# A change to a kernel

A Trainium2 kernel in raw Bass. Each change is traced through the code before it is run; then its result is given, and at the end why.

## The inputs

From the reference program:

~~~python
kernel_name = 'mk_sandwich_d1_jaxref_r8_cf1b76'
~~~

The reference program's inputs, by name, type and shape:

~~~text
L0_attn_x: float32 [16, 256, 256]
L0_attn_W_Q: float32 [16, 256, 128]
L0_attn_W_K: float32 [16, 256, 128]
L0_attn_W_V: float32 [16, 256, 128]
L0_attn_W_O: float32 [16, 128, 256]
L0_attn_b_Q: float32 [16, 128]
L0_attn_b_K: float32 [16, 128]
L0_attn_b_V: float32 [16, 128]
L0_attn_b_O: float32 [256]
L0_ffn_gate_W_packed: int32 [2048, 128]
L0_ffn_gate_scales: float32 [2048, 8]
L0_ffn_up_W_packed: int32 [2048, 128]
L0_ffn_up_scales: float32 [2048, 8]
L0_ffn_down_W_packed: int32 [256, 1024]
L0_ffn_down_scales: float32 [256, 64]
~~~

## The kernel

This version passes the check below. Parts that the changes do not touch are left out, as marked.

~~~python
import concourse.bass as bass
from concourse import mybir
from contextlib import ExitStack
F32 = mybir.dt.float32
F32R = mybir.dt.float32r
I32 = mybir.dt.int32
F16 = mybir.dt.float16
ALU = mybir.AluOpType
ACT = mybir.ActivationFunctionType
P = 128
D = 256
KT = D // P
HEADS = 16
E = 128
SEQ = 256
CHUNK = 512
TT = CHUNK // P
TOKENS = 16 * SEQ
NCH = TOKENS // CHUNK
HG = 4
EPS = 1e-5
MASKED = -100000.0 * float(E) ** 0.5
SCALE = float(E) ** -0.5
MLP = 2048
NT = MLP // P
BLK = 32
PIECES = 3 * NT
GELU_C = 0.7978845608028654
GELU_A = 0.044715
def both(a, b, h):
    return (a, h), (b, h if a == "q" else h + 1)
PAIRS = [both("q", "k", 0), both("q", "k", 1), both("v", "v", 0), both("v", "v", 2),
# ... lines 33 to 39 stand in the diff
def piece_of_step(n):
    c, j = n // HEADS, n % HEADS
    if c and j in W4_SLOTS:
# ... lines 43 to 54 stand in the diff
        self.sem, self.value = sem, value
    def add(self, ins, by=1):
        ins.then_inc(self.sem, by)
        self.value += by
        return self.value
def split_count(kind, h):
    return 1 + [(kind, h) in pair for pair in PAIRS].index(True)
STEPS_ALL = NCH * HEADS
def step_plan(n):
    last = STEPS_ALL - 1
    if n == last:
        return [("gu", 0), ("T", n), ("out", n - 3), ("z", n - 2), ("pT", n - 1), ("gu", 1)]
# ... lines 67 to 72 stand in the diff
    if n > 2:
        plan += [("out", n - 3)]
    if n % HEADS == HEADS - 2:
# ... lines 76 to 85 stand in the diff
        plan = step_plan(n)
        if n > 1 and ("scores", n + 1) in plan:
            plan.remove(("z", n - 2))
            plan.insert(plan.index(("scores", n + 1)) + 1, ("z", n - 2))
        yield from ((n, kind, m) for kind, m in plan)
FULLS = ("q", "k", "v", "z", "xT")
LAST_Z = ("z", STEPS_ALL - 1)
def whole(kind, m):
    return kind == "v" and m % 2 == 1
def full_key(n, kind, m):
    if kind == "xT":
        return (kind, n // HEADS + 1, m)
    if kind == "v":
        return (kind, n // HG, m)
    return (kind, m)
def full_places():
    place = {("xT", 0, 0): 0, ("xT", 0, 1): 1, ("q", 0): 2, ("k", 0): 3}
    gates, late, at = {}, [], len(place)
    for n, kind, m in STEPS:
        if kind == "gu" and m < 2:
            gates[m] = at
            at += 1
        elif kind in FULLS:
            key = full_key(n, kind, m)
            if kind == "z" and n == STEPS_ALL:
                at = place["z", m - 1] + FB
# ... lines 112 to 120 left out
def bank_of(key):
    return PLACE[key] % FB
def nth(key):
    return ORDER[PLACE[key]] + 1
def split(key):
    return SPLITS[PLACE[key]] + 1
def copied(key):
    return COPIES[PLACE[key]] + 1
class Memory:
    def __init__(self, nc, ctx):
        def sb(name, shape, dt=F32):
            return ctx.enter_context(nc.sbuf_tensor(name, shape, dt))
        self.ident = sb("ident", [P, P])
        self.power = sb("power", [P, TT])
# ... lines 135 to 141 left out
        self.w4_all = [big[:, s, :].rearrange("p (n r e) -> p n r e", r=2, e=P) for s in range(2)]
        self.wo_p = [sb(f"wo_{s}", [P, HEADS, D], F32R) for s in ("hi", "lo")]
        self.raw = sb("w_raw", [P, RAW, 2, D])
        self.bias_q = sb("bias_q", [P, HEADS])
        self.bias_k = sb("bias_k", [P, HEADS])
        self.bias_v = sb("bias_v", [P, HEADS])
        self.bias_o = sb("bias_o", [P, D])
        self.x_in = sb("x_in", [P, TT, D])
        self.x_res = sb("x_res", [P, TT, D])
        self.stream = sb("stream", [P, TT, D])
        self.xnT = [sb(f"xnT_{s}", [P, KT, CHUNK], F32R) for s in ("hi", "lo")]
        self.qT = [[sb(f"qT{i}_{s}", [P, 2, P], F32R) for s in ("hi", "lo")] for i in range(2)]
        self.kT = [[sb(f"kT{i}_{s}", [P, CHUNK], F32R) for s in ("hi", "lo")] for i in range(2)]
        self.q_early = [sb(f"q_early{i}", [P, 2, P]) for i in range(2)]
        self.k_early = [sb(f"k_early{i}", [P, 2, P]) for i in range(2)]
        self.v = [sb(f"v_{s}", [P, TT // 2, HG * E], F32R) for s in ("hi", "lo")]
# ... lines 158 to 160 left out
        self.pT = [sb(f"pT_{s}", [P, 2, 2, P], F32R) for s in ("hi", "lo")]
        self.turned = sb("turned", [P, 4, 3, 2, 32])
        self.back = [sb(f"back{i}", [P, 4, 3, 2, 32]) for i in range(2)]
        self.zT = [sb(f"zT_{s}", [P, CHUNK], F32R) for s in ("hi", "lo")]
        self.nmax = [[sb(f"nmax{i}{b}", [P, 2]) for b in range(2)] for i in range(2)]
        self.sums = [sb(f"sums{i}", [P, 4]) for i in range(2)]
        self.rsum = [sb(f"rsum{i}", [P, 4]) for i in range(2)]
# ... lines 168 to 172 left out
        self.stats = sb("stats", [P, TT, 6])
        self.mv = sb("mv", [P, TT, 2])
        self.var_eps = sb("var_eps", [P, TT])
        self.rstd = sb("rstd", [P, TT])
# ... lines 177 to 183 left out
        self.fbank = [bank(f"fbank{i}", [P, 512]) for i in range(FB)]
        self.ubank = [bank(f"ubank{i}", [P, 512]) for i in range(UB)]
        self.obank = [bank(f"obank{i}", [P, 2, D]) for i in range(2)]
        self.gbank = [*(self.fbank[GATES[i] % FB] for i in range(2)), self.fbank[bank_of(LAST_Z)]]
        self.hbank = [self.ubank[(2 * STEPS_ALL - UB + i) % UB] for i in range(3)]
    def parts_of(self, pair):
        (kind, h), _ = pair
# ... lines 191 to 195 left out
class Signals:
    def __init__(self, nc, ctx):
        def sem(name):
            return ctx.enter_context(nc.semaphore(name))
# ... lines 200 to 202 left out
        self.bias = sem("bias_loaded")
        self.const = sem("const_ready")
        self.words = sem("words_loaded")
        self.spread = sem("words_spread")
        self.w4 = sem("w4_dequantised")
        self.w4_hi = sem("w4_hi")
# ... lines 209 to 214 stand in the diff
        self.stored = sem("x1_stored")
        self.var = sem("variance_ready")
        self.rstd = sem("rstd_ready")
        self.xn = sem("xn_ready")
        self.full = sem("full_ready")
        self.hi = sem("full_hi")
        self.lo = sem("full_lo")
        self.late = sem("v_late_copied")
        self.scores = sem("scores_ready")
        self.masked = sem("masked_ready")
        self.exp = sem("exp_ready")
        self.rsum = sem("sums_inverted")
# ... lines 227 to 236 left out
        self.xT = sem("x1nT_ready")
# ... lines 238 to 240 left out
        self.up = sem("up_ready")
        self.sq = sem("square_ready")
        self.arg = sem("tanh_argument_ready")
        self.tanh = sem("tanh_ready")
        self.inter = sem("inter_ready")
        self.iT_hi = sem("inter_hi")
# ... lines 247 to 267 stand in the diff
        return [("down", j)] + ahead
    return ahead + [("down", j)]
MLP_STEPS = [(c, j, kind, m) for c in range(NCH) for j in range(NT) for kind, m in mlp_plan(c, j)]
def slot(n):
    c, m = n // NT, n % NT
    if c == 0 and m < 4:
# ... lines 274 to 305 stand in the diff
        sp.dma_start(mem.words[:], words_v[:, n * P:(n + 1) * P]).then_inc(s.words, 16)
        sp.dma_start(mem.scale[:], scales_v[:, n * P:(n + 1) * P].unsqueeze(1).broadcast_to(
            [P // 16, 16, P])).then_inc(s.words, 16)
    def w4_store(n):
# ... lines 310 to 329 stand in the diff
            bq, bk, bv, bo = biases
# ... lines 331 to 345 stand in the diff
        if done is not None:
# ... lines 347 to 369 stand in the diff
        if c < NCH - 1:
# ... lines 371 to 383 stand in the diff
        if bias is None:
            return act.activation(dst, bank, ACT.Copy)
        return act.activation(dst, bank, ACT.Identity, bias=bias)
    def queries(n, i, bank, bias):
        by_half = bank.rearrange("p (b r e) -> p b r e", r=2, e=P)
        full(n, mem.qT[i][0][:], by_half[:, :, 1, :], bias)
        act.activation(mem.q_early[i][:], by_half[:, :, 0, :], ACT.Identity,
                       bias=bias).then_inc(s.hi, 1)
    def keys(n, i, bank, bias):
        by_half = bank.rearrange("p (b r e) -> p b r e", r=2, e=P)
        full(n, mem.kT[i][0][:], bank, bias)
        act.activation(mem.k_early[i][:], by_half[:, :, 0, :], ACT.Identity,
                       bias=bias).then_inc(s.hi, 1)
    def exps(u, i, b):
        act.wait_ge(s.masked, u + 1)
        pr, nmax, sums = mem.probs[b], mem.nmax[i][b], mem.sums[i][:, 2 * b:2 * b + 2]
        act.activation(pr[:, 0:P], pr[:, 0:P], ACT.Exp, bias=nmax[:, 0:1],
                       scale=-1.0, accum_out=sums[:, 0:1])
        act.activation(pr[:, P:384], pr[:, P:384], ACT.Exp, bias=nmax[:, 1:2],
                       scale=-1.0, accum_out=sums[:, 1:2]).then_inc(s.exp, 1)
    def w4_hi(n):
        act.wait_ge(s.w4, n + 1)
        if n:
            act.wait_ge(s.w4_stored, n * 32)
        act.activation(mem.w4_hi[:], mem.w4[:], ACT.Copy).then_inc(s.w4_hi, 1)
# ... lines 409 to 414 left out
                       scale=GELU_C * GELU_A).then_inc(s.tanh, 1)
    def inter_hi(n, j):
        act.wait_ge(s.inter, n + 1)
        act.activation(mem.iT[j % 4][0], mem.act_v[j % 2], ACT.Copy).then_inc(s.iT_hi, 1)
    def weights_hi(n):
# ... lines 420 to 435 stand in the diff
            key = full_key(n, kind, m)
            count, bank = nth(key), mem.fbank[bank_of(key)][:]
            if kind == "q":
                queries(count, h % 2, bank, mem.bias_q[:, h:h + 1])
            elif kind == "k":
                keys(count, h % 2, bank, mem.bias_k[:, h:h + 1])
                for pair in pairs_of_step(n):
                    weights_hi(pair)
# ... lines 444 to 446 left out
            elif whole(kind, m):
                full(count, mem.v_late[:, m // 2, :], bank).then_inc(s.late, 1)
            elif kind == "v":
                full(count, mem.v[0][:, m // 2, :], bank).then_inc(s.hi, 1)
            elif kind == "z":
                full(count, mem.zT[0][:], bank, mem.bias_v[:, h:h + 1]).then_inc(s.hi, 1)
            else:
                full(count, mem.xnT[0][:, m, :], bank).then_inc(s.hi, 1)
        elif kind == "pT":
            act.wait_ge(s.back, 64 * (m + 1))
            act.activation(mem.pT[0][:].rearrange("p u b (a j) -> p (u b) a j", j=32),
                           mem.back[m % 2][:, :, 0:2].rearrange("p a u b j -> p (u b) a j"),
                           ACT.Copy).then_inc(s.pT_hi, 1)
        elif kind == "scores":
            for b in range(2):
                exps(2 * m + b, h % 2, b)
        elif kind == "gu":
            square(m, m)
            if m:
                inter_hi(m - 1, m - 1)
            tanh(m, m)
    act.wait_ge(s.w4_stored, PIECES * 32)
    act.wait_ge(s.words, PIECES * 32)
    for c, j, kind, m in MLP_STEPS:
        n = c * NT + m
        if kind == "xT":
            for kt in range(KT):
                act.wait_ge(s.xT, c * KT + kt + 1)
                act.activation(mem.xnT[0][:, kt, :], (mem.gbank, mem.hbank)[kt][0][:],
                               ACT.Copy).then_inc(s.xT_hi, 1)
        elif kind == "gu":
# ... lines 478 to 486 stand in the diff
                ins = act.activation(mem.stream[:, 2 * i:2 * i + 2, :], mem.obank[i][:], ACT.Copy)
            ins.then_inc(s.down_used, 1)
def tensor_program(nc, pe, mem, s):
    def three(out, a, b, start, stop, skip=False):
        nc.tensor.matmul(out, a[0], b[0], start=start, stop=False, skip_group_check=skip)
        nc.tensor.matmul(out, a[0], b[1], start=False, stop=False, skip_group_check=skip)
        return nc.tensor.matmul(out, a[1], b[0], start=False, stop=stop, skip_group_check=skip)
    def bank_free(place):
        before = place - FB
        if before in COPIES:
            pe.wait_ge(s.late, COPIES[before] + 1)
        elif before >= 0:
            pe.wait_ge(s.lo, SPLITS[before] + 1)
    def project(bank, h, which):
        for kt in range(KT):
            last = three(bank[:], [p[:, h, which, kt, :] for p in mem.wqk_p],
                         [p[:, kt, :] for p in mem.xnT], kt == 0, kt == KT - 1)
        last.then_inc(s.full, 1)
    def transpose_x(src, kt, bank):
        for t in range(TT):
            last = nc.tensor.transpose(bank[:, t * P:(t + 1) * P], src[:, t, kt:D:KT], mem.ident[:])
        return last
    def scores(u, i, b):
        bank, o = mem.ubank[u % UB], b * SEQ
        nc.tensor.matmul(bank[:, 0:P], mem.q_early[i][:, b, :], mem.k_early[i][:, b, :],
                         start=True, stop=True)
        three(bank[:, P:384], [p[:, b, :] for p in mem.qT[i]],
              [p[:, o:o + SEQ] for p in mem.kT[i]], True, True).then_inc(s.scores, 1)
# ... lines 515 to 540 stand in the diff
            key = full_key(n, kind, m)
            bank = mem.fbank[bank_of(key)]
            bank_free(PLACE[key])
        if kind in ("q", "k"):
            if kind == "q" and m < HEADS:
                pe.wait_ge(s.w_split, split_count("k", m))
            if kind == "q" and h == 0:
                pe.wait_ge(s.lo, split(("xT", m // HEADS, KT - 1)))
# ... lines 549 to 555 stand in the diff
            if m == 0 and c == 0:
                pe.wait_ge(s.w_split, split_count("v", first + HG - 1))
            for kt in range(KT):
                last = three(bank[:].rearrange("p (h e) -> p h e", h=HG),
                             [p[:, kt, m * P:(m + 1) * P] for p in mem.xnT],
                             [p[:, first:first + HG, kt, :] for p in mem.wv_p],
                             kt == 0, kt == KT - 1)
            last.then_inc(s.full, 1)
        elif kind == "scores":
            pe.wait_ge(s.lo, split(("k", m)))
            for b in range(2):
# ... lines 567 to 569 left out
                scores(u, h % 2, b)
        elif kind == "z":
            if m % HG == 0:
                pe.wait_ge(s.lo, split(("v", m // HG, TT - 2)))
                pe.wait_ge(s.late, copied(("v", m // HG, TT - 1)))
            e0 = (m % HG) * E
# ... lines 576 to 584 left out
            last.then_inc(s.full, 1)
        elif kind == "out":
            pe.wait_ge(s.lo, split(("z", m)))
            if h == 0 and m:
                pe.wait_ge(s.out_used, m // HEADS)
            if m < HEADS:
                pe.wait_ge(s.w_split, split_count("o", m))
            for t in range(TT):
                last = three(mem.obank[t // 2][:, t % 2, :],
                             [p[:, t * P:(t + 1) * P] for p in mem.zT],
                             [p[:, h, :] for p in mem.wo_p],
                             h == 0 and t % 2 == 0, h == HEADS - 1, skip=True)
            if h == HEADS - 1:
                last.then_inc(s.out, 1)
        elif kind == "gu":
            if m == 0:
                pe.wait_ge(s.lo, split(("xT", NCH, KT - 1)))
            if m < 2:
                bank_free(GATES[m])
                pe.wait_ge(s.masked, 2 * STEPS_ALL - 2 + m)
            else:
                pe.wait_ge(s.inter, before_in_slot(m) + 1)
            gate_up(m)
    for c, j, kind, m in MLP_STEPS:
# ... lines 609 to 615 stand in the diff
            ahead = c * NT + m
            if ahead == 4:
                pe.wait_ge(s.lo, split(LAST_Z))
                pe.wait_ge(s.masked, 2 * STEPS_ALL)
            elif m == NT:
                pe.wait_ge(s.xT_lo, c * KT + KT)
            else:
                pe.wait_ge(s.inter, before_in_slot(ahead) + 1)
            gate_up(ahead)
        else:
            pe.wait_ge(s.iT_hi, n + 1)
            pe.wait_ge(s.iT_lo, n + 1)
            if m == 0:
                pe.wait_ge(s.out_used, NCH)
                if c:
# ... lines 631 to 641 stand in the diff
    xn, x_in, x_res = mem.stream, mem.x_in, mem.x_res
    def after(ins):
        chain.add(ins)
        dve.wait_ge(s.dve, chain.value)
    def full(n, dst, hi, bank, bias=None):
        dve.wait_ge(s.hi, n)
        if bias is None:
            ins = dve.tensor_tensor(dst, bank, hi.bitcast(F32), ALU.subtract)
        else:
            ins = dve.scalar_tensor_tensor(dst, bank, bias, hi.bitcast(F32), ALU.add, ALU.subtract)
        ins.then_inc(s.lo, 1)
    def queries(n, i, bank, bias):
        full(n, mem.qT[i][1][:], mem.qT[i][0][:],
             bank.rearrange("p (b r e) -> p b r e", r=2, e=P)[:, :, 1, :], bias)
    def mask_scores(u, i, b):
        bank, pr, nmax = mem.ubank[u % UB], mem.probs[b], mem.nmax[i][b]
        dve.wait_ge(s.scores, u + 1)
        if u >= 2:
            dve.wait_ge(s.turned, u - 1)
        for lo, hi, part, mask in ((0, P, 0, mem.mask[:, P:SEQ]), (P, 384, 1, mem.mask[:])):
            last = dve.tensor_tensor_reduce(
                out=pr[:, lo:hi], in0=bank[:, lo:hi], in1=mask, scale=-SCALE, scalar=3.0e38,
# ... lines 664 to 671 stand in the diff
        after(last)
    def moments():
        for t in range(TT):
            last = dve.bn_aggr(mem.mv[:, t, :], mem.stats[:, t, :])
        last.then_inc(s.var, 1)
    def standardise(dst, src, t):
        for i in (t, t + 1):
            last = dve.tensor_scalar(dst[:, i, :], src[:, i, :], mem.mv[:, i, 0:1],
                                     mem.rstd[:, i:i + 1], ALU.subtract, ALU.mult)
        return last
    def finish_x1(part, c):
        if part in (0, 1):
            stats_of(xn, 2 * part)
        elif part == 2:
            moments()
        elif part in (3, 4):
            dve.wait_ge(s.rstd, x1_norm(c))
# ... lines 689 to 707 stand in the diff
    def spread(n):
        dve.wait_ge(s.words, n * 32 + 32)
        if n:
            dve.wait_ge(s.w4, n)
        after(dve.tensor_scalar(mem.spread[:], mem.words[:], 0xF0, 12, ALU.bitwise_and,
                                ALU.logical_shift_left))
        after(dve.scalar_tensor_tensor(mem.spread[:], mem.words[:], 0xF, mem.spread[:],
# ... lines 715 to 717 left out
        after(dve.tensor_scalar(mem.spread[:], mem.spread[:], 0x70007, 9, ALU.bitwise_and,
# ... lines 719 to 723 left out
    def extra(c, j, place):
        for part in X1_AT.get((j, place), ()) if c else ():
            finish_x1(part, c)
        for part in NEXT_AT.get((j, place), ()):
            norm_next_x(part, c)
        piece = piece_of_step(c * HEADS + j)
        if piece is not None and place == ("end" if j % HG == 1 else "sum"):
            spread(piece)
    def argument(n, j):
        dve.wait_ge(s.sq, n + 1)
        dve.scalar_tensor_tensor(mem.th[j % 2], mem.th[j % 2], 1.0 / GELU_A,
                                 mem.gbank[slot(n)][:], ALU.add, ALU.mult).then_inc(s.arg, 1)
    def gated(n, j):
        dve.wait_ge(s.tanh, n + 1)
        act_v = mem.act_v[j % 2]
        after(dve.scalar_tensor_tensor(act_v, mem.th[j % 2], 1.0, mem.gbank[slot(n)][:],
                                       ALU.add, ALU.mult))
# ... lines 741 to 765 stand in the diff
            key = full_key(n, kind, m)
            if whole(kind, m):
                if m == TT - 1:
                    extra(c, j, "end")
                continue
            count, bank = split(key), mem.fbank[bank_of(key)][:]
            if kind == "q":
                queries(count, h % 2, bank, mem.bias_q[:, h:h + 1])
            elif kind == "k":
                full(count, mem.kT[h % 2][1][:], mem.kT[h % 2][0][:], bank, mem.bias_k[:, h:h + 1])
            elif kind == "v":
                full(count, mem.v[1][:, m // 2, :], mem.v[0][:, m // 2, :], bank)
            elif kind == "z":
                full(count, mem.zT[1][:], mem.zT[0][:], bank, mem.bias_v[:, h:h + 1])
                if n < STEPS_ALL - 1:
                    invert_sums(n + 1, (n + 1) % 2)
                    extra(c, j, "sum")
            else:
                full(count, mem.xnT[1][:, m, :], mem.xnT[0][:, m, :], bank)
        elif kind == "T":
# ... lines 786 to 803 left out
        elif kind == "out" and m == STEPS_ALL - 4:
            dve.wait_ge(s.turned, 2 * STEPS_ALL)
            gated(0, 0)
        elif kind == "out" and h == HEADS - 1:
            dve.wait_ge(s.out, m // HEADS + 1)
            for i in range(2):
                last = dve.tensor_tensor(xn[:, 2 * i:2 * i + 2, :], mem.obank[i][:],
                                         mem.bias_o[:].unsqueeze(1).broadcast_to([P, 2, D]),
                                         ALU.add)
            last.then_inc(s.out_used, 1)
            dve.wait_ge(s.out_used, m // HEADS + 1)
    y = mem.stream
    def finish_y(part, c):
        if part in (0, 1):
            if c:
                dve.wait_ge(s.down_used, c)
            stats_of(y, 2 * part)
            if part == 1:
                moments()
        elif part in (2, 3):
            dve.wait_ge(s.rstd, y_norm(c))
            after(standardise(y, y, 2 * (part - 2)))
        else:
            t = 2 * (part - 4)
# ... lines 828 to 841 stand in the diff
        elif part in (2, 3):
            dve.wait_ge(s.rstd, y_next_norm(c))
            last = standardise(x_in, x_in, 2 * (part - 2))
            if part == 3:
                last.then_inc(s.xn, 1)
    def between(c, j):
        if j < 6:
            finish_y(j, c)
        elif 7 <= j < 11 and c < NCH - 1:
            norm_next_y(j - 7, c)
    for c, j, kind, m in MLP_STEPS:
        n = c * NT + m
        if kind == "xT":
            for kt in range(KT):
                dve.wait_ge(s.xT_hi, c * KT + kt + 1)
                dve.tensor_tensor(mem.xnT[1][:, kt, :], (mem.gbank, mem.hbank)[kt][0][:],
                                  mem.xnT[0][:, kt, :].bitcast(F32),
                                  ALU.subtract).then_inc(s.xT_lo, 1)
        elif kind == "gu":
            argument(n, m)
            if n >= 2:
                dve.wait_ge(s.iT_lo, n - 1)
            gated(n, m)
            if c == 0 and m < 9:
                for part in ((0, 1) if m == 4 else (m - 3,)):
# ... lines 867 to 874 stand in the diff
    pool.memset(mem.power[:], -0.5).then_inc(s.const, 1)
    pool.wait_ge(s.pool, 2)
    pool.affine_select(out=mem.ident[:], in_=mem.ident[:], compare_op=ALU.not_equal, fill=1.0,
                       base=0, pattern=[[-1, P]], channel_multiplier=1).then_inc(s.const, 1)
    pool.affine_select(out=mem.mask[:, P:SEQ], in_=mem.mask[:, P:SEQ], compare_op=ALU.is_ge,
                       fill=MASKED, base=0, pattern=[[-1, P]],
                       channel_multiplier=1).then_inc(s.const, 1)
    pool.wait_ge(s.const, 3)
    chain = Tally(s.pool, 2)
    def roots(count):
        pool.wait_ge(s.var, count)
# ... lines 886 to 891 stand in the diff
            pool.wait_ge(s.w4_stored, n * 32)
        pair = mem.spread[:].bitcast(F16).rearrange("p (w r) -> p r w", r=2)
        chain.add(pool.tensor_scalar(mem.scale[:], mem.scale[:], 16384.0, 1.0, ALU.mult, ALU.mult))
        pool.wait_ge(s.pool, chain.value)
        for r in range(2):
            last = pool.tensor_tensor(mem.w4[:, r, :], pair[:, r, :], mem.scale[:], ALU.mult)
        last.then_inc(s.w4, 1)
    def w4_lo(n):
        pool.wait_ge(s.w4_hi, n + 1)
# ... lines 901 to 908 stand in the diff
                last = pool.tensor_scalar(pr[:, lo:hi], pr[:, lo:hi], mem.rsum[i][:, at:at + 1],
                                          1.0, ALU.mult, ALU.mult)
            last.then_inc(s.probs, 1)
    def weights_lo(n):
        pool.wait_ge(s.w_hi, n + 1)
# ... lines 914 to 920 stand in the diff
        pool.wait_ge(s.iT_hi, n + 1)
        hi, lo = mem.iT[j % 4]
        pool.tensor_tensor(lo, mem.act_v[j % 2], hi.bitcast(F32),
                           ALU.subtract).then_inc(s.iT_lo, 1)
    for n, kind, m in STEPS:
        c, j = n // HEADS, n % HEADS
        if kind == "T":
# ... lines 928 to 930 left out
            piece = piece_of_step(n - 1) if n else None
            if piece is not None:
                scaled(piece)
                w4_lo(piece)
            if c and j == X1_ROOTS:
                roots(x1_norm(c))
            if j == NEXT_ROOTS:
                roots(next_norm(c))
        elif kind == "pT":
            pool.wait_ge(s.pT_hi, m + 1)
            hi, lo = mem.pT
            pool.tensor_tensor(lo[:].rearrange("p u b (a j) -> p (u b) a j", j=32),
                               mem.back[m % 2][:, :, 0:2].rearrange("p a u b j -> p (u b) a j"),
                               hi[:].bitcast(F32).rearrange("p u b (a j) -> p (u b) a j", j=32),
                               ALU.subtract).then_inc(s.pT_lo, 1)
        elif kind == "gu" and m:
            inter_lo(m - 1, m - 1)
    for c, j, kind, m in MLP_STEPS:
        if kind == "gu":
            inter_lo(c * NT + m - 1, m - 1)
            if j == (2 if c == 0 else 1):
                roots(y_norm(c))
# ... lines 953 to 959 stand in the diff
    x1 = nc.dram_tensor("x1_scratch", (TOKENS, D), F32, kind="Internal").ap()
    x1_v = x1.rearrange("(t p) d -> p t d", p=P)
    w4_v = [nc.dram_tensor(f"w4_{s}_scratch", (P, PIECES, 2, P), F32, kind="Internal").ap()
            for s in ("hi", "lo")]
    turned_v = nc.dram_tensor("turned_scratch", (2, 4, 32, 4, 192), F32, kind="Internal").ap()
    with ExitStack() as ctx:
        mem, s = Memory(nc, ctx), Signals(nc, ctx)
        block = ctx.enter_context(nc.Block())
        @block.sync
        def _(sp):
            load_program(sp, mem, s, x_v, w_pairs, (bq, bk, bv, bo), words, scales, w4_v, x1_v,
                         turned_v, out_v)
# ... lines 972 to 983 left out
def kernel(**inputs):
# ... lines 985 to 991 left out
    for kind in "qkv":
# ... lines 993 to 996 left out
    def columns(kind):
        gate, up = (given[f"ffn_{m}_{kind}"].reshape(q, P, 2, -1).transpose(3, 0, 2, 1)
# ... lines 999 to 1020 left out
~~~

## The check

Each version is built for the chip and then run in the instruction-level simulator with its race detector on. The run must end, and the outputs must be finite and agree with the reference within bounds. A version can fail by a data race, a semaphore race, a deadlock, NaN or inf, wrong values, a read of memory that it has not written, or a refusal by the build. The simulator fills memory that was never written with NaN and refuses most reads of bytes that still belong to an earlier tile.

## Change 1, to the kernel above

~~~diff
--- before.py
+++ after.py
@@ -33,7 +33,7 @@
          both("q", "k", 2), both("q", "k", 3)]
 for h in range(0, HEADS - HG, HG):
     PAIRS += [both("o", "o", h), both("q", "k", h + 4), both("q", "k", h + 5), both("o", "o", h + 2),
-              both("v", "v", h + 4), both("v", "v", h + 6), both("q", "k", h + 6),
+              both("q", "k", h + 6), both("v", "v", h + 4), both("v", "v", h + 6),
               both("q", "k", h + 7)]
 PAIRS += [both("o", "o", HEADS - HG), both("o", "o", HEADS - 2)]
 FIRST_PAIRS = 4
@@ -43,12 +43,15 @@
         piece = (c - 1) * len(W4_SLOTS) + W4_SLOTS.index(j)
         return piece if piece < PIECES else None
     return None
+def w4_place(unit):
+    q, r = unit // 3, unit % 3
+    return 4 * q + 2 * r if r < 2 else 2 * NT + 2 * q
 def pairs_of_step(n):
     first = FIRST_PAIRS + 2 * n
     return range(first, min(first + 2, len(PAIRS)))
 RAW = 2
 FB, UB = 3, 3
-W4_SLOTS = [1, 3, 5, 7, 9, 11, 13]
+W4_SLOTS = [1, 3, 5, 7, 9, 11, 13, 15]
 X1_ROOTS, NEXT_ROOTS = 6, 13
 class Tally:
     def __init__(self, sem, value=0):
@@ -67,6 +70,9 @@
     if n == last + 1:
         return [("out", n - 3), ("z", n - 2), ("pT", n - 1), ("gu", 2), ("out", n - 2),
                 ("z", n - 1), ("gu", 3), ("out", n - 1)]
+    values = [("v", t) for t in range(TT)]
+    if n == 0:
+        return [("q", 1), ("k", 1), ("scores", 0), *values, ("T", 0), ("scores", 1)]
     plan = [("q", n + 1), ("k", n + 1), ("T", n)]
     if n % HEADS == HEADS - 2:
         plan += [("xT", 0)]
@@ -76,10 +82,8 @@
         plan += [("xT", 1)]
     if n > 1:
         plan += [("z", n - 2)]
-    if n > 0:
-        plan += [("pT", n - 1)]
-    values = [("v", t) for t in range(TT)] if n % HG == 1 else []
-    return plan + (values + [("scores", n + 1)] if n == 1 else [("scores", n + 1)] + values)
+    plan += [("pT", n - 1), ("scores", n + 1)]
+    return plan + values if n > 1 and n % HG == 1 else plan
 STEPS = [(n, kind, m) for n in range(STEPS_ALL + 1) for kind, m in step_plan(n)]
 def vector_steps():
     for n in range(STEPS_ALL + 1):
@@ -209,6 +213,10 @@
         self.w4_lo = sem("w4_lo")
         self.w4_stored = sem("w4_stored")
         self.w4_all = [sem(f"w4_loaded{q}") for q in range(NT // 2)]
+        self.first_x = [sem(f"first_x_loaded{t}") for t in range(TT)]
+        self.first_xn = sem("first_xn_ready")
+        self.first_xT = sem("first_half_xT_ready")
+        self.first_hi = sem("first_half_xT_hi")
         self.x = sem("x_loaded")
         self.xres = sem("x_res_loaded")
         self.res_used = sem("residual_added")
@@ -247,21 +255,25 @@
         self.iT_lo = sem("inter_lo")
         self.down = sem("down_ready")
         self.down_used = sem("down_evacuated")
+        self.last_down = sem("last_down_ready")
+        self.last_y = sem("last_y_ready")
         self.y = sem("y_ready")
         self.yres = sem("y_res_loaded")
         self.y_stored = sem("y_stored")
 def x1_norm(c):
-    return 2 * c + 1
+    return 2 * c + 2
 def next_norm(c):
-    return 2 * c + 2
+    return 2 * c + 3
 def y_norm(c):
-    return 2 * NCH + 2 * c + (1 if c < NCH else 0)
+    return 2 * NCH + 2 * c + (2 if c < NCH else 1)
 def y_next_norm(c):
-    return 2 * NCH + 2 * c + 2
+    return 2 * NCH + 2 * c + 3
 def mlp_plan(c, j):
     ahead = [("gu", j + 2)] if c < NCH - 1 or j + 2 < NT else []
-    if c == 0 and j < 2:
-        ahead = []
+    if c == 0 and j < 3:
+        ahead = [("gu", 4)] if j == 0 else []
+    if c == NCH - 1 and j >= NT - 4:
+        ahead = [("gu", NT - 2), ("gu", NT - 1)] if j == NT - 4 else []
     if j == NT - 3:
         return ahead + ([("xT", 0)] if c < NCH - 1 else []) + [("down", j)]
     if j == NT - 2:
@@ -274,32 +286,49 @@
         return m % 2
     if c == 0:
         return (m - 2) % 3 if m < NT - 2 else m - NT + 3
+    if n == NCH * NT - 1:
+        return 0
     return 1 if m == NT - 1 else m % 3
 def before_in_slot(n):
     return next((i for i in range(n - 1, -1, -1) if slot(i) == slot(n)), None)
 def load_program(sp, mem, s, x_v, w_pairs, biases, words_v, scales_v, w4_v, x1_v, turned_v, out_v):
+    half = TT // 2
     def chunk(view, c):
         return view[:, c * TT:(c + 1) * TT, :]
-    def load_w4(q):
-        last = (6 * q + 5) // 2
-        sp.wait_ge(s.full, nth(("k", (NCH - 1) * HEADS + min(last, HEADS - 1))))
-        if last >= HEADS:
-            sp.wait_ge(s.full, nth(("v", STEPS_ALL // HG - 1, TT - 1)))
-        sp.wait_ge(s.w4_stored, 32 * (6 * q + 6))
+    def part_of(view, c, i):
+        return view[:, c * TT + i * half:c * TT + (i + 1) * half, :]
+    def load_w4(unit):
+        q, r = unit // 3, unit % 3
+        if r < 2:
+            sp.wait_ge(s.full, nth(("k", (NCH - 1) * HEADS + 2 * q + r)))
+        else:
+            sp.wait_ge(s.full, nth(("v", (NCH - 1) * (HEADS // HG) + (2 * q + 1) // HG, TT - 1)))
+        sp.wait_ge(s.w4_stored, 32 * PIECES)
+        at = w4_place(unit)
         for part in range(2):
-            sp.dma_start(mem.w4_all[part][:, 6 * q:6 * q + 6].bitcast(F32),
-                         w4_v[part][:, 6 * q:6 * q + 6]).then_inc(s.w4_all[q], 16)
+            sp.dma_start(mem.w4_all[part][:, at:at + 2].bitcast(F32),
+                         w4_v[part][:, 2 * unit:2 * unit + 2]).then_inc(s.w4_all[q], 16)
     def load_pair(n):
         if n >= RAW:
             sp.wait_ge(s.w_split, n - RAW + 1)
         sp.dma_start(mem.raw[:, n % RAW], w_pairs[n]).then_inc(s.w[n % RAW], 16)
-    def next_x(c, src):
-        sp.wait_ge(s.xn, c + 1)
-        sp.dma_start(mem.x_in[:], src).then_inc(s.x, 16)
-    def finish(c):
-        sp.wait_ge(s.res_used, c * 2)
-        sp.dma_start(chunk(x1_v, c - 1), mem.stream[:]).then_inc(s.stored, 16)
-        sp.dma_start(mem.x_res[:], chunk(x_v, c)).then_inc(s.xres, 16)
+    def next_x(c, i):
+        if c:
+            sp.wait_ge(s.xn, c)
+        else:
+            sp.wait_ge(s.first_xn, TT)
+        if c == NCH - 1:
+            sp.wait_ge(s.stored, 32 * (NCH - 2))
+        src = part_of(x_v, c + 1, i) if c < NCH - 1 else part_of(x1_v, 0, i)
+        sp.dma_start(mem.x_in[:, i * half:(i + 1) * half], src).then_inc(s.x, 16)
+    def store_x1(c, i):
+        sp.wait_ge(s.res_used, (c - 1) * 2 + i + 1)
+        sp.dma_start(part_of(x1_v, c - 1, i),
+                     mem.stream[:, i * half:(i + 1) * half]).then_inc(s.stored, 16)
+    def load_res(c, i):
+        if c:
+            sp.wait_ge(s.res_used, c * 2)
+        sp.dma_start(mem.x_res[:, i * half:(i + 1) * half], part_of(x_v, c, i)).then_inc(s.xres, 16)
     def w4_load(n):
         if n:
             sp.wait_ge(s.w4, n)
@@ -310,20 +339,23 @@
         sp.wait_ge(s.w4_lo, n + 1)
         for part, src in enumerate((mem.w4_hi[:].bitcast(F32), mem.w4[:])):
             sp.dma_start(w4_v[part][:, n:n + 1], src.unsqueeze(1)).then_inc(s.w4_stored, 16)
-    def send_around(n):
+    def send(n):
         i = n % 2
         sp.wait_ge(s.turned, 2 * n + 2)
         if n >= 2:
             sp.wait_ge(s.back, 64 * (n - 1))
         sp.dma_start(turned_v[i].rearrange("a i k c -> (a i) k c"),
                      mem.turned[:].rearrange("p k u b j -> p k (u b j)")).then_inc(s.sent, 16)
+    def fetch(n):
+        i = n % 2
         if n >= 2:
             sp.wait_ge(s.full, nth(("z", n - 2)))
         sp.wait_ge(s.sent, 16 * (n + 1))
         for k in range(4):
             sp.dma_start(mem.back[i][32 * k:32 * k + 32].rearrange("p a u b j -> p a (u b j)"),
                          turned_v[i][:, :, k].rearrange("a i c -> i a c")).then_inc(s.back, 16)
-    sp.dma_start(mem.x_in[:], chunk(x_v, 0)).then_inc(s.x, 16)
+    for t in range(TT):
+        sp.dma_start(mem.x_in[:, t:t + 1], x_v[:, t:t + 1, :]).then_inc(s.first_x[t], 16)
     for n in range(FIRST_PAIRS):
         load_pair(n)
         if n == 1:
@@ -331,15 +363,14 @@
             for dst, src in ((mem.bias_q, bq), (mem.bias_k, bk), (mem.bias_v, bv)):
                 sp.dma_start(dst[:], src[:, :]).then_inc(s.bias, 16)
             sp.dma_start(mem.bias_o[:], bo.partition_broadcast(P)).then_inc(s.bias, 16)
-    sp.dma_start(mem.x_res[:], chunk(x_v, 0)).then_inc(s.xres, 16)
     for n in pairs_of_step(0):
         load_pair(n)
-    next_x(0, chunk(x_v, 1))
     for n in range(STEPS_ALL):
         c, j = n // HEADS, n % HEADS
-        send_around(n)
+        send(n)
         for pair in pairs_of_step(n + 1):
             load_pair(pair)
+        fetch(n)
         if n == HEADS - 1:
             w4_load(0)
         done = piece_of_step(n - 1) if n else None
@@ -347,23 +378,26 @@
             w4_store(done)
             if done + 1 < PIECES:
                 w4_load(done + 1)
-        if c and j == 10:
-            finish(c)
-            if c == 1:
-                sp.wait_ge(s.stored, 16)
-        if j == 14 and 0 < c + 1 < NCH:
-            next_x(c + 1, chunk(x_v, c + 2) if c + 1 < NCH - 1 else chunk(x1_v, 0))
-        if c == NCH - 1:
-            for q in range(NT // 2):
-                if j == min((6 * q + 5) // 2, HEADS - 2) + 1:
-                    load_w4(q)
+        if j in (3, 5):
+            next_x(c, (j - 3) // 2)
+        elif c and j in (11, 13):
+            store_x1(c, (j - 11) // 2)
+        elif j == 15:
+            load_res(c, 0)
+            if c == NCH - 1:
+                load_res(c, 1)
+        elif c and j == 1:
+            load_res(c - 1, 1)
+        if c == NCH - 1 and j >= 2:
+            load_w4(j - 2)
+    for unit in range(HEADS - 2, PIECES // 2):
+        load_w4(unit)
     def finish_y(c):
         sp.wait_ge(s.y, c + 1)
         dst = chunk(out_v, c - 1) if c else chunk(x1_v, NCH - 1)
         sp.dma_start(dst, mem.stream[:]).then_inc(s.y_stored, 16)
-        if c < NCH:
-            sp.dma_start(mem.x_res[:], chunk(x1_v, c)).then_inc(s.yres, 16)
-    sp.wait_ge(s.stored, 16 * (NCH - 1))
+        sp.dma_start(mem.x_res[:], chunk(x1_v, c)).then_inc(s.yres, 16)
+    sp.wait_ge(s.stored, 32 * (NCH - 1))
     for c in range(NCH):
         if c == NCH - 2:
             sp.wait_ge(s.y_stored, 16)
@@ -371,13 +405,16 @@
             if c:
                 sp.wait_ge(s.xT, c * KT)
             else:
-                sp.wait_ge(s.xn, NCH + 1)
+                sp.wait_ge(s.xn, NCH)
             sp.dma_start(mem.x_in[:], chunk(x1_v, c + 1)).then_inc(s.x, 16)
         if c == NCH - 1:
             sp.wait_ge(s.y_stored, 16)
         finish_y(c)
-    finish_y(NCH)
-    sp.wait_ge(s.y_stored, 16 + NCH * 16)
+    for i in range(2):
+        sp.wait_ge(s.last_y, i + 1)
+        sp.dma_start(part_of(out_v, NCH - 1, i),
+                     mem.stream[:, i * half:(i + 1) * half]).then_inc(s.y_stored, 16)
+    sp.wait_ge(s.y_stored, 16 * NCH + 32)
 def scalar_program(act, mem, s):
     def full(n, dst, bank, bias=None):
         act.wait_ge(s.full, n)
@@ -420,16 +457,19 @@
         act.wait_ge(s.w[n % RAW], 16 * (n // RAW + 1))
         act.activation(mem.parts_of(PAIRS[n])[0], mem.raw[:, n % RAW], ACT.Copy).then_inc(s.w_hi, 1)
     weights_hi(0)
+    act.wait_ge(s.first_xT, 1)
+    for kt in range(KT):
+        act.activation(mem.xnT[0][:, kt, 0:SEQ], mem.fbank[bank_of(("xT", 0, kt))][:, 0:SEQ],
+                       ACT.Copy).then_inc(s.first_hi, 1)
+    weights_hi(1)
     for kt in range(KT):
         key = ("xT", 0, kt)
-        full(nth(key), mem.xnT[0][:, kt, :], mem.fbank[bank_of(key)][:]).then_inc(s.hi, 1)
+        full(nth(key), mem.xnT[0][:, kt, SEQ:], mem.fbank[bank_of(key)][:, SEQ:]).then_inc(s.hi, 1)
     act.wait_ge(s.bias, 64)
-    for kind, part, bias in (("q", queries, mem.bias_q), ("k", keys, mem.bias_k)):
-        part(nth((kind, 0)), 0, mem.fbank[bank_of((kind, 0))][:], bias[:, 0:1])
-    for n in range(1, FIRST_PAIRS):
-        weights_hi(n)
-    for b in range(2):
-        exps(b, 0, b)
+    weights_hi(2)
+    queries(nth(("q", 0)), 0, mem.fbank[bank_of(("q", 0))][:], mem.bias_q[:, 0:1])
+    keys(nth(("k", 0)), 0, mem.fbank[bank_of(("k", 0))][:], mem.bias_k[:, 0:1])
+    weights_hi(3)
     for n, kind, m in STEPS:
         c, j, h = n // HEADS, n % HEADS, m % HEADS
         if kind in FULLS:
@@ -478,9 +518,9 @@
             square(n, m)
             inter_hi(n - 1, m - 1)
             tanh(n, m)
+        elif m == NT - 1 and c == NCH - 1:
+            inter_hi(n, m)
         elif m == NT - 1:
-            if c == NCH - 1:
-                inter_hi(n, m)
             act.wait_ge(s.y_stored, c * 16 + 16)
             act.wait_ge(s.down, c + 1)
             for i in range(2):
@@ -515,26 +555,29 @@
     def gate_up(n):
         i = n % NT
         if n < NT and i % 2 == 0:
-            pe.wait_ge(s.w4_all[i // 2], 32)
+            pe.wait_ge(s.w4_all[i // 2], 96)
         for up, banks in ((0, mem.gbank), (1, mem.hbank)):
             for kt in range(KT):
-                piece = 6 * (i // 2) + 2 * (i % 2) + up
+                piece = w4_place(3 * (i // 2) + i % 2) + up
                 last = three(banks[slot(n)][:], [p[:, piece, kt, :] for p in mem.w4_all],
                              [p[:, kt, :] for p in mem.xnT], kt == 0, kt == KT - 1)
             last.then_inc(s.up if up else s.gate, 1)
     pe.wait_ge(s.const, 3)
-    pe.wait_ge(s.xn, 1)
-    for kt in range(KT):
-        transpose_x(mem.stream, kt, mem.fbank[bank_of(("xT", 0, kt))]).then_inc(s.full, 1)
+    for t in range(TT):
+        pe.wait_ge(s.first_xn, t + 1)
+        for kt in range(KT):
+            last = nc.tensor.transpose(mem.fbank[bank_of(("xT", 0, kt))][:, t * P:(t + 1) * P],
+                                       mem.stream[:, t, kt:D:KT], mem.ident[:])
+            if t == TT - 1:
+                last.then_inc(s.full, 1)
+        if t == 1:
+            last.then_inc(s.first_xT, 1)
     pe.wait_ge(s.lo, KT)
     pe.wait_ge(s.w_split, split_count("k", 0))
     for m, kind in enumerate("qk"):
         key = (kind, 0)
         bank_free(PLACE[key])
         project(mem.fbank[bank_of(key)], 0, m)
-    pe.wait_ge(s.lo, KT + 2)
-    for b in range(2):
-        scores(b, 0, b)
     for n, kind, m in STEPS:
         c, j, h = n // HEADS, n % HEADS, m % HEADS
         if kind in FULLS:
@@ -549,7 +592,7 @@
             project(bank, h, 0 if kind == "q" else 1)
         elif kind == "xT":
             if m == 0:
-                pe.wait_ge(s.xn, c + 2)
+                pe.wait_ge(s.xn, c + 1)
             transpose_x(mem.stream, m, bank).then_inc(s.full, 1)
         elif kind == "v":
             first = j // HG * HG
@@ -609,7 +652,7 @@
         n = c * NT + m
         if kind == "xT":
             pe.wait_ge(s.inter, c * NT + NT - 3)
-            pe.wait_ge(s.xn, NCH + 2 + c)
+            pe.wait_ge(s.xn, NCH + 1 + c)
             for kt in range(KT):
                 transpose_x(mem.x_in, kt, (mem.gbank, mem.hbank)[kt][0]).then_inc(s.xT, 1)
         elif kind == "gu":
@@ -631,11 +674,13 @@
                     pe.wait_ge(s.down_used, c)
             for t in range(TT):
                 out = mem.obank[t // 2][:, t % 2, :].rearrange("p (h e) -> p h e", e=P)
-                k = 6 * (m // 2) + 4
+                k = w4_place(3 * (m // 2) + 2)
                 last = three(out, [p[:, t * P:(t + 1) * P] for p in mem.iT[m % 4]],
                              [p[:, k:k + 2, m % 2, :] for p in mem.w4_all],
                              m == 0 and t % 2 == 0, m == NT - 1, skip=True)
-            if m == NT - 1:
+                if c == NCH - 1 and m == NT - 1:
+                    last.then_inc(s.last_down, 1)
+            if c < NCH - 1 and m == NT - 1:
                 last.then_inc(s.down, 1)
 def vector_program(dve, mem, s):
     chain = Tally(s.dve)
@@ -664,8 +709,10 @@
                 op0=ALU.add, op1=ALU.min, accum_out=nmax[:, part:part + 1])
         last.then_inc(s.masked, 1)
     def invert_sums(n, i):
-        dve.wait_ge(s.exp, 2 * n + 2)
-        dve.reciprocal(mem.rsum[i][:], mem.sums[i][:]).then_inc(s.rsum, 1)
+        for b in range(2):
+            dve.wait_ge(s.exp, 2 * n + b + 1)
+            dve.reciprocal(mem.rsum[i][:, 2 * b:2 * b + 2],
+                           mem.sums[i][:, 2 * b:2 * b + 2]).then_inc(s.rsum, 1)
     def stats_of(src, t):
         for i in (t, t + 1):
             last = dve.bn_stats(mem.stats[:, i, :], src[:, i, :])
@@ -689,19 +736,19 @@
             after(standardise(xn, xn, 2 * (part - 3)))
         else:
             t = 2 * (part - 5)
-            dve.wait_ge(s.xres, c * 16)
+            dve.wait_ge(s.xres, c * 32)
             dve.tensor_tensor(xn[:, t:t + 2, :], xn[:, t:t + 2, :], x_res[:, t:t + 2, :],
                               ALU.add).then_inc(s.res_used, 1)
     def norm_next_x(part, c):
         if part in (0, 1):
-            dve.wait_ge(s.x, c * 16 + 32)
+            dve.wait_ge(s.x, c * 32 + 32)
             stats_of(x_in, 2 * part)
         elif part == 2:
             moments()
         else:
             dve.wait_ge(s.rstd, next_norm(c))
             if c:
-                dve.wait_ge(s.stored, c * 16)
+                dve.wait_ge(s.stored, c * 32)
             last = standardise(xn, x_in, 2 * (part - 3))
             if part == 4:
                 last.then_inc(s.xn, 1)
@@ -741,25 +788,33 @@
         dve.wait_ge(s.up, n + 1)
         dve.scalar_tensor_tensor(act_v, act_v, 0.5, mem.hbank[slot(n)][:],
                                  ALU.mult, ALU.mult).then_inc(s.inter, 1)
-    dve.wait_ge(s.x, 16)
-    for t in (0, 2):
-        stats_of(x_in, t)
-    moments()
-    dve.wait_ge(s.rstd, 1)
-    for t in (0, 2):
-        last = standardise(xn, x_in, t)
-    last.then_inc(s.xn, 1)
+    def half_moments(i):
+        for t in (2 * i, 2 * i + 1):
+            last = dve.bn_aggr(mem.mv[:, t, :], mem.stats[:, t, :])
+        last.then_inc(s.var, 1)
+    for i in range(2):
+        for t in (2 * i, 2 * i + 1):
+            dve.wait_ge(s.first_x[t], 16)
+            last = dve.bn_stats(mem.stats[:, t, :], x_in[:, t, :])
+        after(last)
+        half_moments(i)
+    for t in range(TT):
+        dve.wait_ge(s.rstd, t // 2 + 1)
+        dve.tensor_scalar(xn[:, t, :], x_in[:, t, :], mem.mv[:, t, 0:1], mem.rstd[:, t:t + 1],
+                          ALU.subtract, ALU.mult).then_inc(s.first_xn, 1)
+    for kt in range(KT):
+        dve.wait_ge(s.first_hi, kt + 1)
+        dve.tensor_tensor(mem.xnT[1][:, kt, 0:SEQ], mem.fbank[bank_of(("xT", 0, kt))][:, 0:SEQ],
+                          mem.xnT[0][:, kt, 0:SEQ].bitcast(F32), ALU.subtract)
     for kt in range(KT):
         key = ("xT", 0, kt)
-        full(split(key), mem.xnT[1][:, kt, :], mem.xnT[0][:, kt, :], mem.fbank[bank_of(key)][:])
+        full(split(key), mem.xnT[1][:, kt, SEQ:], mem.xnT[0][:, kt, SEQ:],
+             mem.fbank[bank_of(key)][:, SEQ:])
     dve.wait_ge(s.bias, 64)
     queries(split(("q", 0)), 0, mem.fbank[bank_of(("q", 0))][:], mem.bias_q[:, 0:1])
     full(split(("k", 0)), mem.kT[0][1][:], mem.kT[0][0][:], mem.fbank[bank_of(("k", 0))][:],
          mem.bias_k[:, 0:1])
     dve.wait_ge(s.const, 3)
-    for b in range(2):
-        mask_scores(b, 0, b)
-    invert_sums(0, 0)
     for n, kind, m in vector_steps():
         c, j, h = n // HEADS, n % HEADS, m % HEADS
         if kind in FULLS:
@@ -828,14 +883,14 @@
             if c:
                 dve.wait_ge(s.yres, c * 16)
             else:
-                dve.wait_ge(s.xres, NCH * 16)
+                dve.wait_ge(s.xres, NCH * 32)
             last = dve.tensor_tensor(y[:, t:t + 2, :], y[:, t:t + 2, :], x_res[:, t:t + 2, :],
                                      ALU.add)
             if part == 5:
                 last.then_inc(s.y, 1)
     def norm_next_y(part, c):
         if part in (0, 1):
-            dve.wait_ge(s.x, (NCH + 2 + c) * 16)
+            dve.wait_ge(s.x, NCH * 32 + (c + 1) * 16)
             stats_of(x_in, 2 * part)
             if part == 1:
                 moments()
@@ -867,8 +922,23 @@
                     finish_y(part, c)
             else:
                 between(c, j)
-    for part in range(6):
-        finish_y(part, NCH)
+    for i in range(2):
+        for t in (2 * i, 2 * i + 1):
+            dve.wait_ge(s.last_down, t + 1)
+            last = dve.bn_stats(mem.stats[:, t, :], mem.obank[i][:, t % 2, :])
+        after(last)
+        half_moments(i)
+    dve.wait_ge(s.y_stored, NCH * 16)
+    dve.wait_ge(s.yres, NCH * 16)
+    for i in range(2):
+        dve.wait_ge(s.rstd, y_norm(NCH) + i)
+        for t in (2 * i, 2 * i + 1):
+            last = dve.tensor_scalar(y[:, t, :], mem.obank[i][:, t % 2, :], mem.mv[:, t, 0:1],
+                                     mem.rstd[:, t:t + 1], ALU.subtract, ALU.mult)
+        after(last)
+        t = 2 * i
+        dve.tensor_tensor(y[:, t:t + 2, :], y[:, t:t + 2, :], x_res[:, t:t + 2, :],
+                          ALU.add).then_inc(s.last_y, 1)
 def pool_program(pool, mem, s):
     pool.memset(mem.ident[:], 0.0).then_inc(s.pool, 1)
     pool.memset(mem.mask[:], 0.0).then_inc(s.pool, 1)
@@ -886,6 +956,14 @@
         chain.add(pool.tensor_scalar(mem.var_eps[:], mem.mv[:, :, 1], EPS, 1.0, ALU.add, ALU.mult))
         pool.wait_ge(s.pool, chain.value)
         pool.tensor_tensor(mem.rstd[:], mem.var_eps[:], mem.power[:], ALU.pow).then_inc(s.rstd, 1)
+    def half_roots(count, i):
+        pool.wait_ge(s.var, count)
+        tiles = slice(2 * i, 2 * i + 2)
+        chain.add(pool.tensor_scalar(mem.var_eps[:, tiles], mem.mv[:, tiles, 1], EPS, 1.0, ALU.add,
+                                     ALU.mult))
+        pool.wait_ge(s.pool, chain.value)
+        pool.tensor_tensor(mem.rstd[:, tiles], mem.var_eps[:, tiles], mem.power[:, tiles],
+                           ALU.pow).then_inc(s.rstd, 1)
     def scaled(n):
         pool.wait_ge(s.spread, n + 1)
         if n:
@@ -901,8 +979,8 @@
         pool.tensor_tensor(mem.w4[:], mem.w4[:], mem.w4_hi[:].bitcast(F32),
                            ALU.subtract).then_inc(s.w4_lo, 1)
     def normalise(n, i):
-        pool.wait_ge(s.rsum, n + 1)
         for b in range(2):
+            pool.wait_ge(s.rsum, 2 * n + b + 1)
             pr = mem.probs[b]
             for lo, hi, part in ((0, P, 0), (P, 384, 1)):
                 at = 2 * b + part
@@ -914,7 +992,8 @@
         hi, lo = mem.parts_of(PAIRS[n])
         pool.tensor_tensor(lo, mem.raw[:, n % RAW], hi.bitcast(F32),
                            ALU.subtract).then_inc(s.w_split, 1)
-    roots(1)
+    for i in range(2):
+        half_roots(i + 1, i)
     for n in range(FIRST_PAIRS):
         weights_lo(n)
     def inter_lo(n, j):
@@ -953,7 +1032,8 @@
             elif j == 8 and c < NCH - 1:
                 roots(y_next_norm(c))
     inter_lo(NCH * NT - 1, NT - 1)
-    roots(y_norm(NCH))
+    for i in range(2):
+        half_roots(y_norm(NCH) + i, i)
 def block_kernel(nc, x, w_pairs, bq, bk, bv, bo, words, scales, out):
     x_v = x.rearrange("b (t p) d -> p (b t) d", p=P)
     out_v = out.rearrange("b (t p) d -> p (b t) d", p=P)
~~~

### Trace

1. The diff, hunk by hunk.
- `PAIRS`: weight-pair order. `w4_place`: slots in `w4_all`. `W4_SLOTS` gains 15.
- `step_plan`: the first values and scores 0 move into step 0.
- `Signals`: nine semaphores (`first_x` ×4, `first_xn`, `first_xT`, `first_hi`, `last_down`, `last_y`).
- `x1_norm`, `next_norm`, `y_norm`, `y_next_norm`: indices into `s.var` and `s.rstd`.
- `mlp_plan`, `slot`: for c = 0, `gu 4` moves to j = 0; the tail of the last chunk changes.
- `load_program`: half-chunk loads and stores, 24 `load_w4` units, `send`/`fetch` split.
- `scalar_program`, `tensor_program`: first transposes in halves, `w4_all` wait 96, per-tile `last_down`.
- `vector_program`: prologue, `invert_sums` per b, thresholds, a last-chunk tail reading `obank`.
- `pool_program`: `half_roots`, `rsum` per b, prologue and tail.

2. Weight pairs. Step n covers pairs 4+2n and 5+2n. Step 3 has qk6 and v4; step 4 has v6 and qk7. The values of heads 4–7 are projected at step 5 and k7 at step 6, each after its pair. The waits use `split_count`, which follows the list. This closes.

3. Step 0 and the F banks. Places are xT0=0, xT1=1, q0=2, k0=3, q1=4, k1=5, v0..v3=6..9. With `FB` = 3, v0 waits for k0's split, v1 for q1's, v2 for k1's and v3 for v0's. `weights_hi(3)` and `weights_lo(3)` precede the loop, so `split_count("v", 3)` = 4 is met. `invert_sums(0, 0)` was removed. The Vector lines that invert the first sums (around the `T` and scores handlers) are left out, so their treatment of step 0 stays open.

4. `load_w4`. Unit 3q+r with r < 2 writes two pieces at 4q+2r, the space of head 2q+r, and waits for that head's last k. Unit 3q+2 writes at 32+2q and waits for the matching value group. `piece = w4_place(3 * (i // 2) + i % 2) + up` reads the same slots. Three units times two DMAs times 16 gives 96, as waited. Eight slots over chunks 1..6 give 48 pieces, the last stored at step 112, before `w4_stored` ≥ 1536 is awaited from step 114. This closes.

5. Half-chunk DMAs. `s.x`: each chunk adds 32, and Vector waits c*32+32; at c = 7 that totals 256. The MLP waits 256+(c+1)*16. `s.stored`: 14 stores give 224 = 32*7. `s.xres`: (c,0) at j = 15 and (c,1) at j = 1 of the next chunk, both at j = 15 for c = 7, give 256 = `NCH * 32`. `s.xn`: 8 after STEPS, then `NCH + 1 + c`. Waits are for full totals. These close.

6. Early reads of half a bank. `if t == 1: last.then_inc(s.first_xT, 1)` releases ScalarE to read columns 0:256 of the two F banks, while TensorE goes on with t = 2 and 3 in columns 256:512 of those same banks. Is that ordered? Bytes are disjoint, but nothing orders the accesses by bank. The Trainium skill's PSUM page says two engines in one bank and quadrant at once raise `PSUM_COLLISION`, disjoint columns included. The same shape recurs at the end: `dve.wait_ge(s.last_down, t + 1)` lets Vector read tile 0 of `obank[0]` while tile 1 is written. This is a real hardware hazard whose appearance depends on timing. Whether this simulator's detector works by bank or by bytes is not shown.

7. Norm counters. The prologue makes `var` and `rstd` 2. `x1_norm(1..7)` are 4, 6, ..., 16 and `next_norm(0..7)` are 3, 5, ..., 17, so STEPS ends at 17. `y_norm(0)` = 18, `y_next_norm(0)` = 19, `y_norm(7)` = 32, and the tail uses 33 and 34. The numbering is consistent provided every `roots` call is still emitted.

8. Is each emitted in the MLP loop? The Pool loop is unchanged:
`if kind == "gu":` / `inter_lo(c * NT + m - 1, m - 1)` / `if j == (2 if c == 0 else 1):` / `roots(y_norm(c))`.
The call sits under `kind == "gu"`, so for c = 0 it needs a `gu` entry with j = 2. Before the change, `mlp_plan(0, 2)` held `("gu", 4)`. Now `if c == 0 and j < 3: ahead = [("gu", 4)] if j == 0 else []` gives:
- j = 0: `gu 4` and `down 0`.
- j = 1: `down 1`.
- j = 2: `down 2`.
- j = 3: `gu 5` and `down 3`.
At j = 0 the Pool test compares 0 with 2 and fails. At j = 2 there is no `gu`. Hence `roots(y_norm(0))` is never emitted.

9. Does anything else raise `s.rstd` to 18 in time? The consumer is Vector: for c = 0, `m == 4` runs `finish_y` parts 0 and 1, and part 1 calls `moments()`, raising `var` to 18. At `m == 5` the part is m-3 = 2: `dve.wait_ge(s.rstd, y_norm(c))`, that is 18, with `rstd` at 17. The next Pool call that raises `rstd` is `roots(y_next_norm(c))` at j == 8, with `gu 10`.
Pool must first pass `inter_lo(6)` at `gu 7`, which waits `iT_hi` ≥ 7. ScalarE's `inter_hi(6)` waits `s.inter` ≥ 7, raised by Vector's `gated(6)`. Vector is held before `gu 6`. Its own `gated(5)` came before the block, so `inter` stops at 6. Pool stops before j = 8, and Vector waits on Pool. The cycle closes on every schedule.

10. Could the other branches rescue it? For c ≥ 1, j = 1 still has `("gu", 3)`, so only `y_norm(0)` is lost. Vector's choice of parts goes by m, not j, so it did not move away from the missing call. Nothing in the tail is reached.

11. The rest, briefly. `gu 4` at j = 0 uses slot 2 and still has its `LAST_Z` and `masked` waits. `iT[0]` is rewritten at `gu 5`, which follows `down 0` on TensorE. The tail's `y_stored` ≥ 128, `yres` ≥ 128 and final 160 agree with eight stores plus two halves.

12. Weighing. The missing Pool `roots(y_norm(0))` is certain: Vector waits for `rstd` 18 in the first MLP chunk, and all engines come to a stop behind it. Of the same-bank overlaps of step 6 the first lies earlier in time, but both depend on timing and on a bank-level detector. The unseen lines of step 3 could only bring another stall or missing inversion. The forecast is a hang.

Verdict before the run: it deadlocks (chance of passing: 3 in 100).

### Result

The version failed with a data race.

~~~text
PsumBankConflict: PSUM bank conflict (core 0): Activation READ(fbank0) and the earlier PE WRITE(fbank0) both use PSUM bank 0, partitions 0-31, and nothing orders them: the earlier instruction is PE instruction #5 and engine Activation is only synchronized with PE instructions through #4.
Prior Instruction I-5180 :  PE Matmult wait:S[first_xn_ready]>=3 out=[dt.float32@fbank0_set+256:[[512, 128], [1, 128]]] in=[dt.float32@ident_set:[[128, 128], [1, 128]], dt.float32@stream_set+512:[[1024, 128], [2, 128]]] start_tensor_calc=True stop_tensor_calc=True is_transpose=True tile_size=(128, 128) tile_position=(0, 0) 
Current Instruction I-1796 : ACT Activation wait:S[first_half_xT_ready]>=1 out=[dt.float32r@xnT_hi_set:[[1024, 128], [1, 256]]] in=[dt.float32@fbank0_set:[[512, 128], [1, 256]], 0, 1, 0] func=ActivationFunctionType.Copy  update:S[first_half_xT_hi]++1
~~~

## Trying a fix

Step 6 found it: Activation reads `fbank0` after `first_half_xT_ready` while PE's transpose at +256, gated by `first_xn_ready` 3, still writes that bank. The repair gives the early half free `ubank`s, makes `last_down` cover a whole `obank`, and moves step 8's missing `roots(y_norm(0))` to j = 0.

~~~diff
--- before.py
+++ after.py
@@ -460,5 +460,5 @@
     act.wait_ge(s.first_xT, 1)
     for kt in range(KT):
-        act.activation(mem.xnT[0][:, kt, 0:SEQ], mem.fbank[bank_of(("xT", 0, kt))][:, 0:SEQ],
+        act.activation(mem.xnT[0][:, kt, 0:SEQ], mem.ubank[kt][:, 0:SEQ],
                        ACT.Copy).then_inc(s.first_hi, 1)
     weights_hi(1)
@@ -567,5 +567,6 @@
         pe.wait_ge(s.first_xn, t + 1)
         for kt in range(KT):
-            last = nc.tensor.transpose(mem.fbank[bank_of(("xT", 0, kt))][:, t * P:(t + 1) * P],
+            bank = mem.ubank[kt] if t < 2 else mem.fbank[bank_of(("xT", 0, kt))]
+            last = nc.tensor.transpose(bank[:, t * P:(t + 1) * P],
                                        mem.stream[:, t, kt:D:KT], mem.ident[:])
             if t == TT - 1:
@@ -805,5 +806,5 @@
     for kt in range(KT):
         dve.wait_ge(s.first_hi, kt + 1)
-        dve.tensor_tensor(mem.xnT[1][:, kt, 0:SEQ], mem.fbank[bank_of(("xT", 0, kt))][:, 0:SEQ],
+        dve.tensor_tensor(mem.xnT[1][:, kt, 0:SEQ], mem.ubank[kt][:, 0:SEQ],
                           mem.xnT[0][:, kt, 0:SEQ].bitcast(F32), ALU.subtract)
     for kt in range(KT):
@@ -925,5 +926,5 @@
     for i in range(2):
         for t in (2 * i, 2 * i + 1):
-            dve.wait_ge(s.last_down, t + 1)
+            dve.wait_ge(s.last_down, 2 * i + 2)
             last = dve.bn_stats(mem.stats[:, t, :], mem.obank[i][:, t % 2, :])
         after(last)
@@ -1028,5 +1029,5 @@
         if kind == "gu":
             inter_lo(c * NT + m - 1, m - 1)
-            if j == (2 if c == 0 else 1):
+            if j == (0 if c == 0 else 1):
                 roots(y_norm(c))
             elif j == 8 and c < NCH - 1:
~~~

TensorE writes t = 2 and 3 into `fbank`s while the early readers use `ubank[0]` and `ubank[1]`; its later `s.lo` wait at `KT` covers Vector's reads before scores reuse them. Each `obank` is read only once both tiles are written. With `gu 4`, Pool waits for `var` 18 after `inter_lo(3)`, so `rstd` 18 arrives. The main risk is the left-out Vector code that must invert the first sums; a wrong condition there would deadlock. Chance of passing: 66 in 100.

The patched version passed the check.

The run confirms that the patched lines together pass, though not on a chip; neither the `last_down` hunk nor the Pool hunk was tested alone. The patch cures the bank conflict by separating the banks and keeps the early half. It gives up the per-tile start in the tail: statistics of each `obank`'s first tile now wait for its second. The forecast's risk over inverting the first sums rested on left-out lines; no stall appeared.

## Why change 1 failed

Bank and partitions decide the case, not bytes: the message needs only missing order. A semaphore that rises after half a bank orders the reader with that half and with nothing written to the bank later. Before the change, `s.full` rose only after all four tiles of a bank, and that protected these reads.

A chip would be harmed whenever the two accesses overlap in time: by the Trainium skill's PSUM page, colliding readers mostly get wrong data.

The trace in hindsight. Step 6 quoted the right increment, the right banks and the right rule, then step 12 set it aside as something that would "depend on timing and on a bank-level detector". The check names a data race among the failures, and the message reports one as two accesses to a PSUM bank that "nothing orders". Missing order is therefore enough, and it holds on every schedule. The pair stands in the prologue, far ahead of the first MLP chunk, so it is met first.

The hang of steps 8 to 10 follows from the printed code, but no run had that fault without the first one, so none showed it. In the patched version the Pool test is `j == (0 if c == 0 else 1)`, which meets `("gu", 4)` at j = 0. Step 6's second overlap, in the `obank` tail, is also gone there: Vector waits `2 * i + 2` before it reads either tile of a bank. No run reached that overlap unpatched.

The doubt that step 3 left open, over the first sums, brought no stall in the patched version.

To carry over. When a change releases a reader after part of a PSUM bank is written, check that every later write to that bank and quadrant by another engine is ordered with the read, whatever the columns. Rank such an unordered pair by where it stands in the program, not by how likely the overlap seems.
